# A change to a kernel

A Trainium2 kernel in raw Bass. Each change is traced through the code before it is run; then its result is given, and at the end why.

## The inputs

The reference program's inputs, by name, type and shape:

~~~text
x: float32 [128, 128, 512]
adj: float32 [128, 128]
L0_gnn_Wq: float32 [512, 512]
L0_gnn_bq: float32 [512]
L0_gnn_Wk: float32 [512, 512]
L0_gnn_bk: float32 [512]
L0_gnn_Wv: float32 [512, 512]
L0_gnn_bv: float32 [512]
L0_gnn_Wo: float32 [512, 512]
L0_gnn_bo: float32 [512]
L1_gnn_Wq: float32 [512, 512]
L1_gnn_bq: float32 [512]
L1_gnn_Wk: float32 [512, 512]
L1_gnn_bk: float32 [512]
L1_gnn_Wv: float32 [512, 512]
L1_gnn_bv: float32 [512]
~~~

## The kernel

This version passes the check below.

~~~python
from contextlib import ExitStack
import concourse.bass as bass
from concourse import mybir
F32 = mybir.dt.float32
F32R = mybir.dt.float32r
ALU = mybir.AluOpType
ACT = mybir.ActivationFunctionType
P = 128
NODES = 128
D = 512
H = 8
HD = D // H
NC = D // P
QB = 4
T = QB * NODES
SCALE = 1.0 / 8.0
EPS = 1e-5
SQ = 32
BLK = P // SQ
MASKED = -1000000000.0
BIG = 3.0e38
FIRST = ["k0", "q0", "v0", "o0"]
SECOND = ["k1", "q1", "v1"]
assert HD * 2 == P and NC * 2 == H and QB * NODES == 512
def adj_resnorm_kernel(nc, x_tok, x_feat, adj, wts, biases, out):
    G = x_feat.shape[0]
    with ExitStack() as ctx:
        def sb(name, shape, dt=F32):
            return ctx.enter_context(nc.sbuf_tensor(name, shape, dt))
        def sem(name):
            return ctx.enter_context(nc.semaphore(name))
        x1_tok = nc.dram_tensor("x1_tok", (G, QB, NODES, D), F32, kind="Internal").ap()
        x1_feat = nc.dram_tensor("x1_feat", (G, QB, P, BLK, NC * SQ), F32, kind="Internal").ap()
        w_next = {n: nc.dram_tensor(f"w_next_{n}", (D, D), F32, kind="Internal").ap() for n in SECOND}
        slots = ["k", "q", "v", "o"]
        w_hi = {n: sb(f"w_hi_{n}", [P, NC, D], F32R) for n in slots}
        w_lo = {n: sb(f"w_lo_{n}", [P, NC, D], F32R) for n in slots}
        xt_hi = [sb(f"xt_hi{i}", [P, NC, T], F32R) for i in range(2)]
        xt_lo = [sb(f"xt_lo{i}", [P, NC, T], F32R) for i in range(2)]
        x_raw = [sb(f"x_raw{i}", [P, D]) for i in range(2)]
        q_all = sb("q_all", [P, NC, T])
        k_all = sb("k_all", [P, NC, T])
        v_first = [sb(f"v_first{i}", [P, D]) for i in range(2)]
        v_other = [sb(f"v_other{b}", [P, D]) for b in range(1, QB)]
        prob = [sb(f"prob{b}", [P, 2, NC, NODES]) for b in range(QB)]
        turned = [sb(f"turned{i}", [P, BLK, 2 * NC * SQ]) for i in range(2)]
        prob_t = [sb(f"prob_t{b}", [P, BLK, 2 * NC * SQ]) for b in range(QB)]
        at_hi = [sb(f"at_hi{b}", [P, NC, NODES], F32R) for b in range(QB)]
        at_lo = [sb(f"at_lo{b}", [P, NC, NODES], F32R) for b in range(QB)]
        x_res = [sb(f"x_res{b}", [P, D]) for b in range(QB)]
        x1 = [sb(f"x1_{i}", [P, D]) for i in range(2)]
        x1_turned = [sb(f"x1_turned{i}", [P, D]) for i in range(2)]
        x1_bias = [sb(f"x1_bias{i}", [P, D]) for i in range(2)]
        mask = [sb(f"mask{l}", [P, NODES]) for l in range(2)]
        bo_row = sb("bo_row", [P, D])
        bv1_row = sb("bv1_row", [P, D])
        bq_col = [sb(f"bq_col{l}", [P, NC]) for l in range(2)]
        bk_col = [sb(f"bk_col{l}", [P, NC]) for l in range(2)]
        bv0_col = sb("bv0_col", [P, NC])
        neg_max = [sb(f"neg_max{b}", [P, 2, NC]) for b in range(QB)]
        row_sum = [sb(f"row_sum{b}", [P, 2, NC]) for b in range(QB)]
        inv_sum = [sb(f"inv_sum{b}", [P, 2, NC]) for b in range(QB)]
        norm = sb("norm", [P, QB, 10])
        stats = [norm[:, b, 0:6] for b in range(QB)]
        mean_var = [norm[:, b, 6:8] for b in range(QB)]
        var_eps = [norm[:, b, 8:9] for b in range(QB)]
        rstd = [norm[:, b, 9:10] for b in range(QB)]
        minus_half = sb("minus_half", [P, 1])
        first_raw = x_raw + x1_bias
        landing = [t[:].rearrange("p a b c -> p (a b c)") for t in prob] + \
                  [t[:].rearrange("p a b -> p (a b)") for t in prob_t]
        ring = [ctx.enter_context(nc.psum_tensor(f"ring{i}", [P, 512], F32)) for i in range(8)]
        K_BANK = [7, 4, 5, 6]
        V_BANK = [7, 4, 5, 6]
        w_in = [sem(f"w_in{i}") for i in range(8)]
        w_next_out = sem("w_next_out")
        w_next_in = {n: [sem(f"w_next_in_{n}{h}") for h in range(2)] for n in SECOND}
        w_hi_set = sem("w_hi_set")
        w_lo_set = sem("w_lo_set")
        small_in = sem("small_in")
        consts_set = sem("consts_set")
        mask_step = sem("mask_step")
        bv_split = sem("bv_split")
        bv_wo_done = sem("bv_wo_done")
        bo_set = sem("bo_set")
        raw_in = [sem(f"raw_in{b}") for b in range(QB)]
        x_hi_set = sem("x_hi_set")
        x_lo_set = sem("x_lo_set")
        x_in = [sem(f"x_in{b}") for b in range(QB)]
        x_res_set = sem("x_res_set")
        k_done = sem("k_done")
        q_done = sem("q_done")
        v_done = sem("v_done")
        k_set = sem("k_set")
        q_set = sem("q_set")
        v_set = sem("v_set")
        score_done = sem("score_done")
        masked_set = sem("masked_set")
        exp_set = sem("exp_set")
        inv_set = sem("inv_set")
        norm_set = sem("norm_set")
        turned_set = sem("turned_set")
        prob_t_in = [sem(f"prob_t_in{b}") for b in range(QB)]
        att_done = sem("att_done")
        at_hi_set = sem("at_hi_set")
        at_lo_set = sem("at_lo_set")
        wo_done = sem("wo_done")
        at1_blocks_set = sem("at1_blocks_set")
        at1_in = [sem(f"at1_in{b}") for b in range(QB)]
        sum_set = sem("sum_set")
        stats_set = sem("stats_set")
        mean_set = sem("mean_set")
        eps_set = sem("eps_set")
        rstd_set = sem("rstd_set")
        ln_set = sem("ln_set")
        x1_turned_set = sem("x1_turned_set")
        x1_bias_set = sem("x1_bias_set")
        x1_feat_out = [sem(f"x1_feat_out{i}") for i in range(2)]
        x1_tok_out = [sem(f"x1_tok_out{i}") for i in range(2)]
        y_out = [sem(f"y_out{b}") for b in range(QB)]
        LAST = 2 * G - 1
        N0 = QB * G
        def need(eng, semaphore, value):
            if not isinstance(value, int) or value > 0:
                eng.wait_ge(semaphore, value)
        def half(t, h):
            return t[:, 2 * h:2 * h + 2, :].rearrange("p c n -> p (c n)")
        def features(t, b):
            return t[:, :, b * NODES:(b + 1) * NODES].rearrange("p c (r t) -> p r c t", r=BLK)
        def raw_view(t):
            return t[:].rearrange("p (r c t) -> p r c t", r=BLK, c=NC)
        def layer_of(quad):
            return quad // G if 0 <= quad < 2 * G else None
        def v_of(quad, b):
            return v_first[quad % 2] if b == 0 else v_other[b - 1]
        def score_bank(b, e):
            return ring[2 * b + e][:].rearrange("p (c n) -> p c n", c=NC)
        def by_head(t):
            return t[:].rearrange("p n (e c q) -> p e c n q", e=2, c=NC)
        def raw_of(quad, b):
            return x1[b - 2] if quad >= G + 3 and b >= 2 else x_raw[b % 2]
        blocks1 = x1_bias + x1_turned
        def attention_turned(b):
            return at_lo[b][:].rearrange("p c n -> p (c n)").bitcast(F32).rearrange("p (r c f) -> p r c f", r=BLK, c=NC)
        block = ctx.enter_context(nc.Block())
        @block.sync
        def _(sp):
            def load_weight(n, h, to, landed):
                sp.dma_start(to.rearrange("p (c n) -> p c n", c=2),
                             wts[n].rearrange("(c p) n -> p c n", p=P)[:, 2 * h:2 * h + 2, :]).then_inc(landed, 16)
            def load_next(n, h):
                sp.dma_start(w_lo[n[0]][:, 2 * h:2 * h + 2, :].bitcast(F32),
                             w_next[n].rearrange("(c p) n -> p c n", p=P)[:, 2 * h:2 * h + 2, :]
                             ).then_inc(w_next_in[n][h], 16)
            def load_raw(s, b, layer):
                if layer == 0:
                    src = x_feat[s, b]
                else:
                    src = x1_feat[s - G, b].rearrange("p r k -> p (r k)")
                    sp.wait_ge(x1_feat_out[b % 2], 64 * (2 * (s - G) + b // 2 + 1))
                if s <= G + 2 or s == G + 3 and b < 2:
                    sp.wait_ge(x_lo_set, QB * s + b - 1)
                elif s == G + 3:
                    sp.wait_ge(x1_turned_set, N0)
                    sp.wait_ge(x1_bias_set, N0)
                else:
                    sp.wait_ge(x_lo_set, QB * s + b - 3)
                sp.dma_start(raw_of(s, b)[:], src).then_inc(raw_in[b], 16)
            def load_res(a, b):
                need(sp, ln_set, QB * a + b - 3)
                if a < G:
                    src = x_tok[a, b]
                else:
                    src = x1_tok[a - G, b]
                    sp.wait_ge(x1_tok_out[b % 2], 16 * (2 * (a - G) + b // 2 + 1))
                sp.dma_start(x_res[b][:], src).then_inc(x_in[b], 16)
            def turn_probs(a, b):
                need(sp, att_done, QB * a + b - 3)
                sp.wait_ge(turned_set, 2 * (QB * a + b) + 2)
                for n in range(BLK):
                    sp.dma_start(prob_t[b][:, n], turned[b % 2][n * SQ:(n + 1) * SQ]).then_inc(prob_t_in[b], 16)
            def store_x1(a, b):
                sp.wait_ge(x1_turned_set, QB * a + b + 1)
                to = x1_feat[a, b].rearrange("(f n) r k -> f n r k", n=BLK)
                for r in range(BLK):
                    sp.dma_start(to[:, :, r, :],
                                 x1_turned[b % 2][r * SQ:(r + 1) * SQ, :].rearrange("p (n k) -> p n k", n=BLK)
                                 ).then_inc(x1_feat_out[b % 2], 16)
                sp.wait_ge(x1_bias_set, QB * a + b + 1)
                sp.dma_start(x1_tok[a, b], x1_bias[b % 2][:]).then_inc(x1_tok_out[b % 2], 16)
            def carry_attention(a, b):
                sp.wait_ge(sum_set, QB * a + b - 3)
                sp.wait_ge(at1_blocks_set, QB * (a - G) + b + 1)
                for n in range(BLK):
                    sp.dma_start(attention_turned(b)[:, n].rearrange("p c f -> p (c f)"),
                                 blocks1[b][n * SQ:(n + 1) * SQ].rearrange("p (n k) -> p n k", n=BLK)
                                 ).then_inc(at1_in[b], 16)
            def store_y(a, b):
                sp.wait_ge(ln_set, QB * a + b + 1)
                sp.dma_start(out[a - G, b], blocks1[b][:]).then_inc(y_out[b], 16)
            def finished(f, b):
                if layer_of(f) == 0:
                    store_x1(f, b)
                else:
                    store_y(f, b)
                if f + 1 <= LAST:
                    load_res(f + 1, b)
            def step(s):
                a, f = s - 1, s - 2
                la, lf, nxt = layer_of(a), layer_of(f), layer_of(s + 1)
                early = 4 if s + 1 >= G + 3 else 2
                if nxt is not None:
                    for b in range(early):
                        load_raw(s + 1, b, nxt)
                if la is not None:
                    turn_probs(a, 2)
                if lf is not None:
                    finished(f, 0)
                    finished(f, 1)
                if la is not None:
                    turn_probs(a, 3)
                if nxt is not None:
                    for b in range(early, QB):
                        load_raw(s + 1, b, nxt)
                if lf is not None:
                    finished(f, 2)
                    finished(f, 3)
                if s == G - 1:
                    sp.wait_ge(w_next_out, 16 * 3)
                    sp.wait_ge(k_done, NC * G)
                    for h in range(2):
                        load_next("k1", h)
                if s == G - 1:
                    sp.wait_ge(q_done, NC * G)
                    for h in range(2):
                        load_next("q1", h)
                if s == 0:
                    for n in SECOND:
                        sp.dma_start(w_next[n], wts[n]).then_inc(w_next_out, 16)
                if la == 1:
                    carry_attention(a, 0)
                    carry_attention(a, 1)
                if s <= LAST:
                    turn_probs(s, 0)
                if la == 1:
                    carry_attention(a, 2)
                    carry_attention(a, 3)
                if s <= LAST:
                    turn_probs(s, 1)
                if s == G - 1:
                    sp.wait_ge(v_done, QB * G)
                    for h in range(2):
                        load_next("v1", h)
            sp.dma_start(first_raw[0][:], x_feat[0, 0]).then_inc(raw_in[0], 16)
            sp.dma_start(first_raw[1][:], x_feat[0, 1]).then_inc(raw_in[1], 16)
            load_weight("k0", 0, landing[0], w_in[0])
            sp.dma_start(first_raw[2][:], x_feat[0, 2]).then_inc(raw_in[2], 16)
            sp.dma_start(first_raw[3][:], x_feat[0, 3]).then_inc(raw_in[3], 16)
            load_weight("k0", 1, landing[1], w_in[1])
            for i in range(2, 8):
                load_weight(FIRST[i // 2], i % 2, landing[i], w_in[i])
            for b in range(QB):
                load_res(0, b)
            for s in range(2 * G + 2):
                step(s)
            for b in range(QB):
                sp.wait_ge(y_out[b], 16 * G)
        @block.tensor
        def _(pe):
            def feature_unit(bank, slot, par, m, done):
                cols = slice(m * P, m * P + P)
                for c in range(NC):
                    parts = [(w_hi[slot], xt_hi[par]), (w_hi[slot], xt_lo[par]), (w_lo[slot], xt_hi[par])]
                    for n, (wp, xp) in enumerate(parts):
                        last = pe.matmul(ring[bank][:], wp[:, c, cols], xp[:, c, :],
                                         start=(c == 0 and n == 0), stop=(c == NC - 1 and n == 2))
                last.then_inc(done, 1)
            def token_unit(bank, hi, lo, slot, done):
                for c in range(NC):
                    parts = [(hi(c), w_hi[slot]), (hi(c), w_lo[slot]), (lo(c), w_hi[slot])]
                    for n, (xp, wp) in enumerate(parts):
                        last = pe.matmul(ring[bank][:], xp, wp[:, c, :],
                                         start=(c == 0 and n == 0), stop=(c == NC - 1 and n == 2))
                last.then_inc(done, 1)
            def keys(s, m):
                feature_unit(K_BANK[m], "k", s % 2, m, k_done)
            def queries(s, m):
                feature_unit(m, "q", s % 2, m, q_done)
            def values(s, b):
                tok = slice(b * NODES, (b + 1) * NODES)
                token_unit(V_BANK[b], lambda c: xt_hi[s % 2][:, c, tok], lambda c: xt_lo[s % 2][:, c, tok], "v", v_done)
            def project_out(a, b):
                pe.wait_ge(at_hi_set, QB * a + b + 1)
                pe.wait_ge(at_lo_set, QB * a + b + 1)
                token_unit(b, lambda c: at_hi[b][:, c, :], lambda c: at_lo[b][:, c, :], "o", wo_done)
            def scores(s, b):
                tok = slice(b * NODES, (b + 1) * NODES)
                for c in range(NC):
                    for e in range(2):
                        rows = slice(e * HD, (e + 1) * HD)
                        last = pe.matmul(score_bank(b, e)[:, c, :], q_all[rows, c, tok], k_all[rows, c, tok],
                                         start=True, stop=True)
                        if c == NC - 1:
                            last.then_inc(score_done, 1)
            def attend(a, b):
                pe.wait_ge(prob_t_in[b], 64 * (a + 1))
                pe.wait_ge(v_set, QB * a + b + 1)
                for c in range(NC):
                    for e in range(2):
                        h = 2 * c + e
                        last = pe.matmul(ring[b][e * HD:(e + 1) * HD, c * NODES:(c + 1) * NODES],
                                         v_of(a, b)[:, h * HD:(h + 1) * HD], by_head(prob_t[b])[:, e, c],
                                         start=True, stop=True)
                last.then_inc(att_done, 1)
            def step(s):
                a = s - 1
                lp, la = layer_of(s), layer_of(a)
                first, turn = s == 0, s == G
                if lp is not None:
                    pe.wait_ge(x_hi_set, QB * s + QB)
                    pe.wait_ge(x_lo_set, QB * s + QB)
                    if first or turn:
                        pe.wait_ge(w_hi_set, 2 if first else 10)
                        pe.wait_ge(w_lo_set, 2 if first else 10)
                    for m in range(NC):
                        if m == 0:
                            need(pe, masked_set, 2 * QB * s)
                        else:
                            need(pe, v_set, QB * a + m + 1)
                        keys(s, m)
                    if first or turn:
                        pe.wait_ge(w_hi_set, 4 if first else 12)
                        pe.wait_ge(w_lo_set, 4 if first else 12)
                    for m in range(NC):
                        if s == 1:
                            pe.wait_ge(bo_set, 1)
                        if layer_of(s - 2) == 0:
                            pe.wait_ge(sum_set, QB * (s - 2) + m + 1)
                        elif layer_of(s - 2) == 1:
                            pe.wait_ge(at1_blocks_set, QB * (s - 2 - G) + m + 1)
                        queries(s, m)
                    if first or turn:
                        pe.wait_ge(w_hi_set, 6 if first else 14)
                        pe.wait_ge(w_lo_set, 6 if first else 14)
                    pe.wait_ge(k_set, NC * s + NC)
                    values(s, 0)
                    pe.wait_ge(q_set, NC * s + NC)
                    scores(s, 0)
                    scores(s, 1)
                    scores(s, 2)
                    pe.wait_ge(v_set, QB * s + 1)
                    scores(s, 3)
                if la is not None:
                    for b in range(QB):
                        if lp is not None:
                            pe.wait_ge(masked_set, 2 * QB * s + b + 1)
                        else:
                            pe.wait_ge(at1_blocks_set, QB * (a - 1 - G) + b + 1)
                        attend(a, b)
                if lp is not None:
                    for b in range(1, QB):
                        pe.wait_ge(masked_set, 2 * QB * s + 4 + b)
                        values(s, b)
                if first:
                    pe.wait_ge(bv_split, 2)
                    pe.wait_ge(w_hi_set, 8)
                    pe.wait_ge(w_lo_set, 8)
                    pe.wait_ge(masked_set, 1)
                    token_unit(0, lambda c: at_hi[0][:, c, :], lambda c: at_lo[0][:, c, :], "o", bv_wo_done)
                if la == 0:
                    for b in range(QB):
                        project_out(a, b)
            for s in range(2 * G + 1):
                step(s)
        @block.scalar
        def _(act):
            small = [(bq_col[0], "bq0"), (bk_col[0], "bk0"), (bv0_col, "bv0"), (bq_col[1], "bq1"), (bk_col[1], "bk1")]
            for tile, n in small:
                act.dma_start(tile[:], biases[n + "_col"]).then_inc(small_in, 16)
            for tile, n in ((bo_row, "bo0"), (bv1_row, "bv1")):
                act.dma_start(tile[:], biases[n].rearrange("(a n) -> a n", a=1).to_broadcast([P, D])
                              ).then_inc(small_in, 16)
            for tile in mask:
                act.dma_start(tile[:], adj).then_inc(small_in, 16)
            def first_high(i):
                act.wait_ge(w_in[i], 16)
                act.activation(half(w_hi[FIRST[i // 2][0]], i % 2), landing[i], ACT.Copy).then_inc(w_hi_set, 1)
            def second_high(i):
                n = SECOND[i // 2][0]
                act.wait_ge(w_next_in[SECOND[i // 2]][i % 2], 16)
                act.activation(half(w_hi[n], i % 2), half(w_lo[n], i % 2).bitcast(F32), ACT.Copy).then_inc(w_hi_set, 1)
            def keys_out(s, m):
                act.wait_ge(k_done, NC * s + m + 1)
                need(act, score_done, 2 * QB * s)
                act.activation(k_all[:, m, :].rearrange("p (b j n) -> p b n j", b=QB, n=SQ),
                               ring[K_BANK[m]][:].rearrange("p (b n j) -> p b n j", b=QB, j=BLK),
                               ACT.Identity, bias=bk_col[layer_of(s)][:, m:m + 1]).then_inc(k_set, 1)
            def queries_out(s, m):
                act.wait_ge(q_done, NC * s + m + 1)
                need(act, score_done, 2 * QB * s)
                act.activation(q_all[:, m, :], ring[m][:], ACT.Identity, bias=bq_col[layer_of(s)][:, m:m + 1]
                               ).then_inc(q_set, 1)
            def values_out(s, b):
                act.wait_ge(v_done, QB * s + b + 1)
                need(act, att_done, QB * (s - 1) + b + 1 if b > 0 else QB * (s - 2) + 1)
                act.activation(v_of(s, b)[:], ring[V_BANK[b]][:], ACT.Copy).then_inc(v_set, 1)
            def exps(a, b):
                for i in range(2):
                    act.wait_ge(masked_set, 2 * (QB * a + b) + i + 1)
                    for n in range(NC):
                        last = act.activation(prob[b][:, i, n, :], prob[b][:, i, n, :], ACT.Exp,
                                              bias=neg_max[b][:, i, n:n + 1], scale=-1.0,
                                              accum_out=row_sum[b][:, i, n:n + 1])
                    last.then_inc(exp_set, 1)
            def attention_high(a, b):
                act.wait_ge(att_done, QB * a + b + 1)
                need(act, wo_done, QB * a + b - 3)
                act.activation(at_hi[b][:].rearrange("p c n -> p (c n)"), ring[b][:], ACT.Copy
                               ).then_inc(at_hi_set, 1)
            def step(s):
                a = s - 1
                lp, la = layer_of(s), layer_of(a)
                if lp is not None:
                    for m in range(NC):
                        keys_out(s, m)
                        if s == 0 and m == 1:
                            first_high(4)
                            first_high(5)
                    for m in range(NC):
                        queries_out(s, m)
                    if s == 0:
                        first_high(6)
                        first_high(7)
                    values_out(s, 0)
                    exps(s, 0)
                    exps(s, 1)
                for b in range(QB):
                    if la == 0:
                        attention_high(a, b)
                if lp is not None:
                    exps(s, 2)
                    values_out(s, 1)
                    values_out(s, 2)
                    exps(s, 3)
                    values_out(s, 3)
                if s == G - 1:
                    for i in range(6):
                        second_high(i)
            for i in range(4):
                first_high(i)
            act.wait_ge(small_in, 16 * 9)
            for s in range(2 * G + 1):
                step(s)
        @block.vector
        def _(dve):
            def first_low(i):
                n = FIRST[i // 2][0]
                dve.wait_ge(w_hi_set, i + 1)
                dve.tensor_tensor(half(w_lo[n], i % 2), landing[i], half(w_hi[n], i % 2).bitcast(F32), ALU.subtract
                                  ).then_inc(w_lo_set, 1)
            def second_low(i):
                n = SECOND[i // 2][0]
                dve.wait_ge(w_hi_set, 9 + i)
                dve.tensor_tensor(half(w_lo[n], i % 2), half(w_lo[n], i % 2).bitcast(F32),
                                  half(w_hi[n], i % 2).bitcast(F32), ALU.subtract).then_inc(w_lo_set, 1)
            def x_high(s, b, raw):
                need(dve, v_done, QB * s - QB)
                dve.wait_ge(raw_in[b], 16 * (s + 1))
                dve.tensor_copy(features(xt_hi[s % 2], b), raw_view(raw)).then_inc(x_hi_set, 1)
            def constants():
                dve.wait_ge(small_in, 16 * 9)
                dve.tensor_scalar(mask[0][:], mask[0][:], -1.0, 1.0, ALU.mult, ALU.add).then_inc(mask_step, 1)
                dve.wait_ge(mask_step, 1)
                dve.tensor_scalar(mask[0][:], mask[0][:], MASKED / SCALE, None, ALU.mult).then_inc(mask_step, 1)
                dve.tensor_scalar(mask[1][:], mask[1][:], 0.0, MASKED / SCALE, ALU.is_equal, ALU.mult
                                  ).then_inc(mask_step, 1)
                dve.wait_ge(mask_step, 3)
                wide = bv0_col[:].unsqueeze(2).to_broadcast([P, NC, NODES])
                dve.tensor_copy(at_hi[0][:], wide).then_inc(bv_split, 1)
                dve.wait_ge(bv_split, 1)
                dve.tensor_tensor(at_lo[0][:], wide, at_hi[0][:].bitcast(F32), ALU.subtract).then_inc(bv_split, 1)
            def add_bias_product():
                dve.wait_ge(bv_wo_done, 1)
                dve.tensor_tensor(bo_row[:], ring[0][:], bo_row[:], ALU.add
                                  ).then_inc(bo_set, 1)
            def mask_scores(s, b, layer):
                need(dve, turned_set, 2 * (QB * s + b) - 6)
                for i in range(2):
                    dve.wait_ge(score_done, 2 * (QB * s + b) + i + 1)
                    for n in range(NC):
                        last = dve.tensor_tensor_reduce(prob[b][:, i, n, :], score_bank(b, i)[:, n, :],
                                                        mask[layer][:], -SCALE, BIG, ALU.add, ALU.min,
                                                        neg_max[b][:, i, n:n + 1])
                    last.then_inc(masked_set, 1)
            def invert_sums(a, b):
                for i in range(2):
                    dve.wait_ge(exp_set, 2 * (QB * a + b) + i + 1)
                    dve.reciprocal(inv_sum[b][:, i, :], row_sum[b][:, i, :]).then_inc(inv_set, 1)
            def turn_blocks(a, b):
                if b >= 2:
                    dve.wait_ge(prob_t_in[b - 2], 64 * (a + 1))
                else:
                    need(dve, prob_t_in[b + 2], 64 * a)
                for i in range(2):
                    dve.wait_ge(norm_set, 2 * (QB * a + b) + i + 1)
                    dve.transpose(by_head(turned[b % 2])[:, i],
                                  prob[b][:, i].rearrange("p h (n k) -> p h n k", k=SQ)).then_inc(turned_set, 1)
            def attention_low(a, b):
                dve.wait_ge(at_hi_set, QB * a + b + 1)
                dve.tensor_tensor(at_lo[b][:].rearrange("p c n -> p (c n)"), ring[b][:],
                                  at_hi[b][:].rearrange("p c n -> p (c n)").bitcast(F32), ALU.subtract
                                  ).then_inc(at_lo_set, 1)
            def residual0(a, b):
                dve.wait_ge(wo_done, QB * a + b + 1)
                dve.wait_ge(x_res_set, QB * a + b + 1)
                dve.tensor_tensor(x_res[b][:], ring[b][:], x_res[b][:], ALU.add).then_inc(sum_set, 1)
            def turn_attention(a, b):
                dve.wait_ge(att_done, QB * a + b + 1)
                if a > G:
                    dve.wait_ge(y_out[b], 16 * (a - G))
                elif b < 2:
                    dve.wait_ge(x1_tok_out[b], 16 * 2 * G)
                else:
                    dve.wait_ge(x1_feat_out[b - 2], 64 * 2 * G)
                dve.transpose(blocks1[b][:].rearrange("p (n c f) -> p c n f", n=BLK, c=NC),
                              ring[b][:].rearrange("p (c q n) -> p c n q", c=NC, n=BLK)).then_inc(at1_blocks_set, 1)
            def residual1(a, b):
                dve.wait_ge(at1_in[b], 64 * (a - G + 1))
                dve.wait_ge(x_in[b], 16 * (a + 1))
                total = x_res[b][:].rearrange("p (c r f) -> p r c f", c=NC, r=BLK)
                dve.tensor_tensor(total, attention_turned(b), total, ALU.add).then_inc(sum_set, 1)
            def statistics(a, b):
                done = QB * a + b + 1
                dve.wait_ge(sum_set, done)
                dve.bn_stats(stats[b], x_res[b][:]).then_inc(stats_set, 1)
                dve.wait_ge(stats_set, done)
                dve.bn_aggr(mean_var[b], stats[b]).then_inc(mean_set, 1)
                dve.wait_ge(mean_set, done)
                dve.tensor_scalar(var_eps[b], mean_var[b][:, 1:2], EPS, None, ALU.add).then_inc(eps_set, 1)
            def normalise(a, b):
                done = QB * a + b + 1
                dve.wait_ge(rstd_set, done)
                if a < G:
                    need(dve, x1_turned_set, done - 2)
                    need(dve, x1_bias_set, done - 2)
                    rows = x1[b % 2]
                else:
                    dve.wait_ge(at1_in[b], 64 * (a - G + 1))
                    rows = blocks1[b]
                dve.tensor_scalar(rows[:], x_res[b][:], mean_var[b][:, 0:1], rstd[b],
                                  ALU.subtract, ALU.mult).then_inc(ln_set, 1)
            def turn_x1(a, b):
                dve.wait_ge(ln_set, QB * a + b + 1)
                need(dve, x1_feat_out[b % 2], 64 * (2 * a + b // 2))
                dve.transpose(x1_turned[b % 2][:], x1[b % 2][:]).then_inc(x1_turned_set, 1)
            def finish_start(f, b):
                if layer_of(f) == 0:
                    residual0(f, b)
                else:
                    residual1(f, b)
                statistics(f, b)
            def finish_end(f, b):
                normalise(f, b)
                if layer_of(f) == 0:
                    turn_x1(f, b)
            def step(s):
                a, f = s - 1, s - 2
                lp, la, lf = layer_of(s), layer_of(a), layer_of(f)
                if lf is not None:
                    finish_start(f, 0)
                    finish_start(f, 1)
                if la is not None:
                    invert_sums(a, 3)
                    turn_blocks(a, 2)
                if lf is not None:
                    finish_end(f, 0)
                    finish_end(f, 1)
                    finish_start(f, 2)
                    finish_start(f, 3)
                if la is not None:
                    turn_blocks(a, 3)
                if lf is not None:
                    finish_end(f, 2)
                    finish_end(f, 3)
                if s == 0:
                    first_low(6)
                    first_low(7)
                if s + 1 <= LAST:
                    for b in range(QB):
                        x_high(s + 1, b, raw_of(s + 1, b))
                if lp is not None:
                    mask_scores(s, 0, lp)
                    mask_scores(s, 1, lp)
                    mask_scores(s, 2, lp)
                    invert_sums(s, 0)
                    mask_scores(s, 3, lp)
                    invert_sums(s, 1)
                for b in range(QB):
                    if la == 0:
                        attention_low(a, b)
                    elif la == 1:
                        turn_attention(a, b)
                    if lp is not None and b == 1:
                        turn_blocks(s, 0)
                if lp is not None:
                    turn_blocks(s, 1)
                    invert_sums(s, 2)
                if s == 0:
                    add_bias_product()
                if s == G - 1:
                    for i in range(6):
                        second_low(i)
            for b in range(QB):
                x_high(0, b, first_raw[b])
            for i in range(4):
                first_low(i)
            constants()
            first_low(4)
            first_low(5)
            for s in range(2 * G + 2):
                step(s)
        @block.gpsimd
        def _(pool):
            def x_low(s, b, raw):
                pool.wait_ge(x_hi_set, QB * s + b + 1)
                pool.tensor_tensor(features(xt_lo[s % 2], b), raw_view(raw), features(xt_hi[s % 2], b).bitcast(F32),
                                   ALU.subtract).then_inc(x_lo_set, 1)
            def add_out_bias(a, b):
                pool.wait_ge(x_in[b], 16 * (a + 1))
                pool.tensor_tensor(x_res[b][:], x_res[b][:], bo_row[:], ALU.add).then_inc(x_res_set, 1)
            def normalise_probs(s, b):
                for i in range(2):
                    pool.wait_ge(inv_set, 2 * (QB * s + b) + i + 1)
                    pool.tensor_tensor(prob[b][:, i], prob[b][:, i],
                                       inv_sum[b][:, i, :].unsqueeze(2).to_broadcast([P, NC, NODES]), ALU.mult
                                       ).then_inc(norm_set, 1)
            def inverse_deviation(a, b):
                pool.wait_ge(eps_set, QB * a + b + 1)
                need(pool, ln_set, QB * a + b - 3)
                pool.tensor_tensor(rstd[b], var_eps[b], minus_half[:], ALU.pow).then_inc(rstd_set, 1)
            def add_value_bias(a, b):
                pool.wait_ge(ln_set, QB * a + b + 1)
                need(pool, x1_tok_out[b % 2], 16 * (2 * a + b // 2))
                pool.tensor_tensor(x1_bias[b % 2][:], x1[b % 2][:], bv1_row[:], ALU.add).then_inc(x1_bias_set, 1)
            def step(s):
                a, f = s - 1, s - 2
                lp, la, lf = layer_of(s), layer_of(a), layer_of(f)
                if lf is not None:
                    inverse_deviation(f, 0)
                    inverse_deviation(f, 1)
                if la is not None:
                    normalise_probs(a, 3)
                if lf == 0:
                    add_value_bias(f, 0)
                    add_value_bias(f, 1)
                if lf is not None:
                    inverse_deviation(f, 2)
                    inverse_deviation(f, 3)
                if lf == 0:
                    add_value_bias(f, 2)
                    add_value_bias(f, 3)
                if s + 1 <= LAST:
                    for b in range(QB):
                        x_low(s + 1, b, raw_of(s + 1, b))
                if s == 0:
                    pool.wait_ge(small_in, 16 * 9)
                if s == 1:
                    pool.wait_ge(bo_set, 1)
                if la == 0:
                    for b in range(QB):
                        add_out_bias(a, b)
                if lp is not None:
                    normalise_probs(s, 0)
                    normalise_probs(s, 1)
                    normalise_probs(s, 2)
            pool.memset(minus_half[:], -0.5).then_inc(consts_set, 1)
            pool.wait_ge(consts_set, 1)
            for b in range(QB):
                x_low(0, b, first_raw[b])
            for s in range(2 * G + 2):
                step(s)
def kernel(**inputs):
    import numpy as np
    import concourse.bacc as bacc
    from concourse.bass_utils import run_bass_kernel_spmd
    nc = bacc.Bacc("TRN2", target_bir_lowering=False, num_devices=1)
    x = np.asarray(inputs["x"])
    graphs = x.shape[0]
    quads = graphs // QB
    arrays = {
        "x_tok": np.ascontiguousarray(x.reshape(quads, QB, NODES, D)),
        "x_feat": np.ascontiguousarray(
            x.reshape(quads, QB, BLK, SQ, BLK, NC, SQ).transpose(0, 1, 6, 4, 2, 5, 3).reshape(quads, QB, P, D)),
        "adj": np.ascontiguousarray(
            np.asarray(inputs["adj"]).reshape(NODES, SQ, BLK).transpose(0, 2, 1).reshape(NODES, NODES)),
    }
    names = {"q0": "L0_gnn_Wq", "k0": "L0_gnn_Wk", "v0": "L0_gnn_Wv", "o0": "L0_gnn_Wo",
             "q1": "L1_gnn_Wq", "k1": "L1_gnn_Wk", "v1": "L1_gnn_Wv"}
    for short, name in names.items():
        w = np.asarray(inputs[name])
        if short != "o0":
            w = w.reshape(BLK, NC, SQ, D).transpose(1, 2, 0, 3).reshape(D, D)
        arrays[f"w_{short}"] = np.ascontiguousarray(w)
        bias = np.asarray(inputs[name.replace("_W", "_b")])
        arrays[f"b_{short}"] = np.ascontiguousarray(bias)
        arrays[f"b_{short}_col"] = np.ascontiguousarray(bias.reshape(NC, P).T)
    aps = {n: nc.dram_tensor(n, a.shape, mybir.dt.from_np(a.dtype), kind="ExternalInput").ap()
           for n, a in arrays.items()}
    out = nc.dram_tensor("out", (quads, QB, NODES, D), F32, kind="ExternalOutput").ap()
    adj_resnorm_kernel(nc, aps["x_tok"], aps["x_feat"], aps["adj"], {s: aps[f"w_{s}"] for s in names},
                       {n.replace("b_", "b"): ap for n, ap in aps.items() if n.startswith("b_")}, out)
    result = run_bass_kernel_spmd(nc, [arrays], core_ids=[0])
    return result.results[0]["out"].reshape(graphs, NODES, D)
~~~

## The check

Each version is built for the chip and then run in the instruction-level simulator with its race detector on. The run must end, and the outputs must be finite and agree with the reference within bounds. A version can fail by a data race, a semaphore race, a deadlock, NaN or inf, wrong values, a read of memory that it has not written, or a refusal by the build. The simulator fills memory that was never written with NaN and refuses most reads of bytes that still belong to an earlier tile. The race detector takes semaphore waits and drains, with what follows from them, as order. Queue order serves between TensorE's matmuls and transposes, except in the row-tile case below; on another engine it does not order a compute instruction's write after an earlier compute instruction's read, whatever the distance. It also counts as data races, when nothing orders them, two engines on one PSUM bank and 32-partition quadrant, reads included; two matmuls from different row tiles of one tiling mode into one bank and quadrant; and two Pool instructions in which different Q7 cores both read or both write the same 16 partitions, the cores being counted from each operand's start partition. A wait on an engine's compute instruction covers its earlier compute instructions. Most reads of SBUF or PSUM bytes last written under another tensor's name are refused, padding included.

## Change 1, to the kernel above

~~~diff
--- before.py
+++ after.py
@@ -77,6 +77,7 @@
         w_next_in = {n: [sem(f"w_next_in_{n}{h}") for h in range(2)] for n in SECOND}
         w_hi_set = sem("w_hi_set")
         w_lo_set = sem("w_lo_set")
+        cols_in = sem("cols_in")
         small_in = sem("small_in")
         consts_set = sem("consts_set")
         mask_step = sem("mask_step")
@@ -84,7 +85,9 @@
         bv_wo_done = sem("bv_wo_done")
         bo_set = sem("bo_set")
         raw_in = [sem(f"raw_in{b}") for b in range(QB)]
+        x_hi_act = sem("x_hi_act")
         x_hi_set = sem("x_hi_set")
+        x_lo_first = sem("x_lo_first")
         x_lo_set = sem("x_lo_set")
         x_in = [sem(f"x_in{b}") for b in range(QB)]
         x_res_set = sem("x_res_set")
@@ -118,6 +121,7 @@
         x1_feat_out = [sem(f"x1_feat_out{i}") for i in range(2)]
         x1_tok_out = [sem(f"x1_tok_out{i}") for i in range(2)]
         y_out = [sem(f"y_out{b}") for b in range(QB)]
+        X_BEFORE = -2
         LAST = 2 * G - 1
         N0 = QB * G
         def need(eng, semaphore, value):
@@ -125,6 +129,10 @@
                 eng.wait_ge(semaphore, value)
         def half(t, h):
             return t[:, 2 * h:2 * h + 2, :].rearrange("p c n -> p (c n)")
+        def columns(t, h):
+            return t[:, :, 2 * P * h:2 * P * (h + 1)]
+        def key_landing(h):
+            return landing[h].rearrange("p (c n) -> p c n", c=NC)
         def features(t, b):
             return t[:, :, b * NODES:(b + 1) * NODES].rearrange("p c (r t) -> p r c t", r=BLK)
         def raw_view(t):
@@ -159,12 +167,16 @@
                     src = x1_feat[s - G, b].rearrange("p r k -> p (r k)")
                     sp.wait_ge(x1_feat_out[b % 2], 64 * (2 * (s - G) + b // 2 + 1))
                 if s <= G + 2 or s == G + 3 and b < 2:
-                    sp.wait_ge(x_lo_set, QB * s + b - 1)
+                    if s == 1 and b < 2:
+                        sp.wait_ge(x_lo_set, b // 2 + 1)
+                        sp.wait_ge(x_lo_first, b)
+                    else:
+                        sp.wait_ge(x_lo_set, X_BEFORE + QB * s + b - 1)
                 elif s == G + 3:
                     sp.wait_ge(x1_turned_set, N0)
                     sp.wait_ge(x1_bias_set, N0)
                 else:
-                    sp.wait_ge(x_lo_set, QB * s + b - 3)
+                    sp.wait_ge(x_lo_set, X_BEFORE + QB * s + b - 3)
                 sp.dma_start(raw_of(s, b)[:], src).then_inc(raw_in[b], 16)
             def load_res(a, b):
                 need(sp, ln_set, QB * a + b - 3)
@@ -219,9 +231,6 @@
                     finished(f, 1)
                 if la is not None:
                     turn_probs(a, 3)
-                if nxt is not None:
-                    for b in range(early, QB):
-                        load_raw(s + 1, b, nxt)
                 if lf is not None:
                     finished(f, 2)
                     finished(f, 3)
@@ -230,6 +239,9 @@
                     sp.wait_ge(k_done, NC * G)
                     for h in range(2):
                         load_next("k1", h)
+                if nxt is not None:
+                    for b in range(early, QB):
+                        load_raw(s + 1, b, nxt)
                 if s == G - 1:
                     sp.wait_ge(q_done, NC * G)
                     for h in range(2):
@@ -251,14 +263,27 @@
                     sp.wait_ge(v_done, QB * G)
                     for h in range(2):
                         load_next("v1", h)
+            def load_key_columns(h):
+                sp.dma_start(key_landing(h), columns(wts["k0"].rearrange("(c p) n -> p c n", p=P), h)).then_inc(w_in[h], 16)
             sp.dma_start(first_raw[0][:], x_feat[0, 0]).then_inc(raw_in[0], 16)
             sp.dma_start(first_raw[1][:], x_feat[0, 1]).then_inc(raw_in[1], 16)
-            load_weight("k0", 0, landing[0], w_in[0])
+            load_key_columns(0)
             sp.dma_start(first_raw[2][:], x_feat[0, 2]).then_inc(raw_in[2], 16)
             sp.dma_start(first_raw[3][:], x_feat[0, 3]).then_inc(raw_in[3], 16)
-            load_weight("k0", 1, landing[1], w_in[1])
-            for i in range(2, 8):
+            load_key_columns(1)
+            for tile, n in ((bk_col[0], "bk0"), (bq_col[0], "bq0")):
+                sp.dma_start(tile[:], biases[n + "_col"]).then_inc(cols_in, 16)
+            load_weight("q0", 0, landing[2], w_in[2])
+            load_weight("q0", 1, landing[3], w_in[3])
+            for tile in mask:
+                sp.dma_start(tile[:], adj).then_inc(small_in, 16)
+            for tile, n in ((bv0_col, "bv0"), (bq_col[1], "bq1"), (bk_col[1], "bk1")):
+                sp.dma_start(tile[:], biases[n + "_col"]).then_inc(small_in, 16)
+            for i in range(4, 8):
                 load_weight(FIRST[i // 2], i % 2, landing[i], w_in[i])
+            for tile, n in ((bo_row, "bo0"), (bv1_row, "bv1")):
+                sp.dma_start(tile[:], biases[n].rearrange("(a n) -> a n", a=1).to_broadcast([P, D])
+                             ).then_inc(small_in, 16)
             for b in range(QB):
                 load_res(0, b)
             for s in range(2 * G + 2):
@@ -317,16 +342,22 @@
                 lp, la = layer_of(s), layer_of(a)
                 first, turn = s == 0, s == G
                 if lp is not None:
-                    pe.wait_ge(x_hi_set, QB * s + QB)
-                    pe.wait_ge(x_lo_set, QB * s + QB)
-                    if first or turn:
-                        pe.wait_ge(w_hi_set, 2 if first else 10)
-                        pe.wait_ge(w_lo_set, 2 if first else 10)
+                    pe.wait_ge(x_hi_set, X_BEFORE + QB * s + QB)
+                    pe.wait_ge(x_lo_set, X_BEFORE + QB * s + QB)
+                    if first:
+                        pe.wait_ge(x_hi_act, 2)
+                        pe.wait_ge(x_lo_first, 2)
+                    if turn:
+                        pe.wait_ge(w_hi_set, 10)
+                        pe.wait_ge(w_lo_set, 10)
                     for m in range(NC):
                         if m == 0:
                             need(pe, masked_set, 2 * QB * s)
                         else:
                             need(pe, v_set, QB * a + m + 1)
+                        if first and m % 2 == 0:
+                            pe.wait_ge(w_hi_set, m // 2 + 1)
+                            pe.wait_ge(w_lo_set, m // 2 + 1)
                         keys(s, m)
                     if first or turn:
                         pe.wait_ge(w_hi_set, 4 if first else 12)
@@ -374,14 +405,12 @@
                 step(s)
         @block.scalar
         def _(act):
-            small = [(bq_col[0], "bq0"), (bk_col[0], "bk0"), (bv0_col, "bv0"), (bq_col[1], "bq1"), (bk_col[1], "bk1")]
-            for tile, n in small:
-                act.dma_start(tile[:], biases[n + "_col"]).then_inc(small_in, 16)
-            for tile, n in ((bo_row, "bo0"), (bv1_row, "bv1")):
-                act.dma_start(tile[:], biases[n].rearrange("(a n) -> a n", a=1).to_broadcast([P, D])
-                              ).then_inc(small_in, 16)
-            for tile in mask:
-                act.dma_start(tile[:], adj).then_inc(small_in, 16)
+            def key_high(h):
+                act.wait_ge(w_in[h], 16)
+                act.activation(columns(w_hi["k"], h), key_landing(h), ACT.Copy).then_inc(w_hi_set, 1)
+            def first_x_high(b):
+                act.wait_ge(raw_in[b], 16)
+                act.activation(features(xt_hi[0], b), raw_view(first_raw[b]), ACT.Copy).then_inc(x_hi_act, 1)
             def first_high(i):
                 act.wait_ge(w_in[i], 16)
                 act.activation(half(w_hi[FIRST[i // 2][0]], i % 2), landing[i], ACT.Copy).then_inc(w_hi_set, 1)
@@ -428,9 +457,10 @@
                             first_high(5)
                     for m in range(NC):
                         queries_out(s, m)
+                        if s == 0 and m < 2:
+                            first_high(6 + m)
                     if s == 0:
-                        first_high(6)
-                        first_high(7)
+                        act.wait_ge(small_in, 16 * 7)
                     values_out(s, 0)
                     exps(s, 0)
                     exps(s, 1)
@@ -446,9 +476,13 @@
                 if s == G - 1:
                     for i in range(6):
                         second_high(i)
-            for i in range(4):
-                first_high(i)
-            act.wait_ge(small_in, 16 * 9)
+            first_x_high(1)
+            key_high(0)
+            first_x_high(3)
+            key_high(1)
+            first_high(2)
+            first_high(3)
+            act.wait_ge(cols_in, 16 * 2)
             for s in range(2 * G + 1):
                 step(s)
         @block.vector
@@ -458,6 +492,14 @@
                 dve.wait_ge(w_hi_set, i + 1)
                 dve.tensor_tensor(half(w_lo[n], i % 2), landing[i], half(w_hi[n], i % 2).bitcast(F32), ALU.subtract
                                   ).then_inc(w_lo_set, 1)
+            def key_low(h):
+                dve.wait_ge(w_hi_set, h + 1)
+                dve.tensor_tensor(columns(w_lo["k"], h), key_landing(h), columns(w_hi["k"], h).bitcast(F32), ALU.subtract
+                                  ).then_inc(w_lo_set, 1)
+            def first_x_low(b):
+                dve.wait_ge(x_hi_act, (b + 1) // 2)
+                dve.tensor_tensor(features(xt_lo[0], b), raw_view(first_raw[b]), features(xt_hi[0], b).bitcast(F32),
+                                  ALU.subtract).then_inc(x_lo_first, 1)
             def second_low(i):
                 n = SECOND[i // 2][0]
                 dve.wait_ge(w_hi_set, 9 + i)
@@ -468,7 +510,7 @@
                 dve.wait_ge(raw_in[b], 16 * (s + 1))
                 dve.tensor_copy(features(xt_hi[s % 2], b), raw_view(raw)).then_inc(x_hi_set, 1)
             def constants():
-                dve.wait_ge(small_in, 16 * 9)
+                dve.wait_ge(small_in, 16 * 5)
                 dve.tensor_scalar(mask[0][:], mask[0][:], -1.0, 1.0, ALU.mult, ALU.add).then_inc(mask_step, 1)
                 dve.wait_ge(mask_step, 1)
                 dve.tensor_scalar(mask[0][:], mask[0][:], MASKED / SCALE, None, ALU.mult).then_inc(mask_step, 1)
@@ -586,7 +628,7 @@
                     first_low(6)
                     first_low(7)
                 if s + 1 <= LAST:
-                    for b in range(QB):
+                    for b in range(QB if s > 0 else 2):
                         x_high(s + 1, b, raw_of(s + 1, b))
                 if lp is not None:
                     mask_scores(s, 0, lp)
@@ -594,6 +636,9 @@
                     mask_scores(s, 2, lp)
                     invert_sums(s, 0)
                     mask_scores(s, 3, lp)
+                    if s == 0:
+                        x_high(1, 2, raw_of(1, 2))
+                        x_high(1, 3, raw_of(1, 3))
                     invert_sums(s, 1)
                 for b in range(QB):
                     if la == 0:
@@ -610,10 +655,14 @@
                 if s == G - 1:
                     for i in range(6):
                         second_low(i)
-            for b in range(QB):
-                x_high(0, b, first_raw[b])
-            for i in range(4):
-                first_low(i)
+            x_high(0, 0, first_raw[0])
+            first_x_low(1)
+            x_high(0, 2, first_raw[2])
+            key_low(0)
+            first_x_low(3)
+            key_low(1)
+            first_low(2)
+            first_low(3)
             constants()
             first_low(4)
             first_low(5)
@@ -622,7 +671,7 @@
         @block.gpsimd
         def _(pool):
             def x_low(s, b, raw):
-                pool.wait_ge(x_hi_set, QB * s + b + 1)
+                pool.wait_ge(x_hi_set, X_BEFORE + QB * s + b + 1 if s > 0 else b // 2 + 1)
                 pool.tensor_tensor(features(xt_lo[s % 2], b), raw_view(raw), features(xt_hi[s % 2], b).bitcast(F32),
                                    ALU.subtract).then_inc(x_lo_set, 1)
             def add_out_bias(a, b):
@@ -663,7 +712,7 @@
                     for b in range(QB):
                         x_low(s + 1, b, raw_of(s + 1, b))
                 if s == 0:
-                    pool.wait_ge(small_in, 16 * 9)
+                    pool.wait_ge(small_in, 16 * 7)
                 if s == 1:
                     pool.wait_ge(bo_set, 1)
                 if la == 0:
@@ -675,8 +724,8 @@
                     normalise_probs(s, 2)
             pool.memset(minus_half[:], -0.5).then_inc(consts_set, 1)
             pool.wait_ge(consts_set, 1)
-            for b in range(QB):
-                x_low(0, b, first_raw[b])
+            x_low(0, 0, first_raw[0])
+            x_low(0, 2, first_raw[2])
             for s in range(2 * G + 2):
                 step(s)
 def kernel(**inputs):
~~~

### Trace

1. Diff in order.
- New semaphores `cols_in`, `x_hi_act`, `x_lo_first`; constant `X_BEFORE = -2`; views `columns` ([P,4,256]) and `key_landing` (1024 columns as 4x256).
- `load_raw`: thresholds on `x_lo_set` shifted by -2, with a special case for s=1, b<2.
- SP step: `load_raw(s+1, 2..3)` moves below `finished(f,2)`, `finished(f,3)` and the `k1` reload.
- SP prologue: k0 loads by column halves; bk0/bq0 on `cols_in`; seven small loads on `small_in`, with four weight loads between the fifth and the sixth.
- PE: shifted waits at step start, and key waits per column half.
- ACT: small loads removed; `key_high`, `first_x_high` added; `first_high(6/7)` moved after queries_out 0 and 1; waits for `small_in` 112 and `cols_in` 32.
- DVE: `key_low`, `first_x_low`; `constants` waits 16*5; x_high(1,2), x_high(1,3) moved later; new prologue.
- Pool: shifted waits, x_low(0,0) and x_low(0,2) only, `small_in` 112.

2. Counts of `x_hi_set`. DVE gives 1 for (0,0), 2 for (0,2), then 3..6 for s=1 and 7..10 for s=2. Pool waits `b // 2 + 1` = 1, 2 at s=0 and `X_BEFORE + QB*s + b + 1` = 3..6 at s=1. The conditional expression covers the whole sum, so s=0 gets the right branch. PE waits 2 at s=0, 6 at s=1, and 4s+2 at s=2G-1, which is the last count of that quad. The ACT share is `x_hi_act` 1 and 2. These agree.

3. Counts of `x_lo_set`: Pool gives 1, 2, then 3..6. DVE gives `x_lo_first` 1, 2. Can the load of (1,1) overwrite x_raw1 while ACT reads it? SP waits `x_lo_first` 1; first_x_low(1) waited on `x_hi_act` (1+1)//2 = 1, so both readers are finished. Load (1,0) needs `x_lo_set` 1, after x_low(0,0), itself after x_high(0,0). Load (1,2) waits -2+4+2-1 = 3, which is x_low(1,0), the prior user of x_raw0. Load (2,0) waits 5, x_low(1,2). For s>G+3 the threshold -2+4s+b-3 at b=0 is 4s-5, whereas x_low(s-1,0) has count -2+4(s-1)+1 = 4s-5. Equal.

4. Key column halves. `keys(0,m)` reads columns m*128 to m*128+128. Half 0 covers m=0,1; half 1 covers m=2,3. PE waits `m // 2 + 1` on `w_hi_set` and `w_lo_set`. ACT's order is key_high(0)=1, key_high(1)=2, first_high(2)=3, (3)=4, (4)=5, (5)=6, (6)=7, (7)=8; DVE's low order gives the same numbers. first_low(6) waits 7 and first_low(7) waits 8. Shapes on both sides are [P,4,256], and key_landing is landing[h] viewed in the same order that its DMA fills. `w_hi` is read under its own name with a bitcast, as fp32 of the same width.

5. Does mask_scores(0,0) overwrite prob0 while key_low(0) reads it on the same engine? It waits for `score_done`, and PE passed `w_lo_set` 2 and 4 before the scores. Closed. landing 4/5 are released through the wait for 6 before values. For landing 6/7, turn_probs(0,2) waits for later DVE transposes that cover first_low(7), which itself waited for ACT.

6. Deadlock over the moved work at step 0. DVE reaches x_high(1,2) after masks 0..3 and invert_sums(0,0). The latter needs exps(0,0), which needs values_out(0,0), `small_in` 112 and the masks, nothing from Pool's x_low(1,2). Pool then runs x_low(1,2), (1,3) and normalise_probs(0,0), which turn_blocks(0,0) needs later. SP's load (1,2) needs count 3, supplied by x_high(1,0) and x_low(1,0), before all that. No cycle. `first_high(6)` after queries_out(0,0) needs q_done 1 and its own `w_in` load; PE's queries need weights up to 4.

7. SP's move at s=G-1: k_done NC*G requires keys(G-1), whose inputs were loaded a step earlier. finished(f,2) needs DVE's finish_end(f,2), which precedes x_high(s+1,2) in DVE's step. The raw load is not needed by either wait. No cycle.

8. Small loads. SP issues mask0, mask1, bv0, bq1, bk1 on `small_in`, then landing 4..7 on `w_in`, then
`for tile, n in ((bo_row, "bo0"), (bv1_row, "bv1")):` also `.then_inc(small_in, 16)`. There is no wait between the fifth and sixth of these. So seven transfers may be in flight, giving 112 in total. ACT and Pool wait for 112, the full sum. DVE waits `dve.wait_ge(small_in, 16 * 5)` = 80. Must those 80 come from the first five? The Trainium skill's "DMA: Bandwidth & Descriptors" says completion is not FIFO per issuing engine, each engine's completion increments land independently, and in-flight DMAs sharing a semaphore can fill one another's count. Thus 80 can include shares of bo_row or bv1_row while adj has not wholly landed in `mask[0]`.

9. Could something else order them? The four intermediate weight loads wait on nothing, and SP's first wait is later, in step(0). Before constants, DVE waits on `raw_in`, `w_hi_set` and `x_hi_act`, none of which gates bo_row's issue or proves the masks landed. Nothing closes it. DVE's next line reads and writes `mask[0]`, then bv0_col is read, so the same hole is also a possible data race; the cause is the ambiguous wait.

10. `cols_in` has two loads and is waited at 32, the full count; `w_in[i]` has one load each; sound. add_bias_product reads bo_row: DVE has by then waited on `exp_set`, from ACT after its `small_in` 112. bq_col[1] and bk_col[1] are covered by ACT's 112. x1_bias as first_raw[2], [3] is rewritten only at s=2 after `ln_set`, long after first_x_low(3). first_x_high is an ACT copy with three free dims, like keys_out's output. Legal.

11. Weighing: the counts, views and moved work hold. The fault is the DVE wait at 80 on a semaphore with 112 possible in flight, present on every schedule as an unordered set of increments. The unordered read of mask0 is its consequence and ranks second. The forecast is a semaphore race on `small_in`.

Verdict before the run: it fails with a semaphore race (chance of passing: 10 in 100).

### Result

The version failed with a semaphore race.

~~~text
SemaphoreRace: DVE (I-27022) waits for semaphore $118 small_in >= 80, which can be met by SP (I-62) (incremented it to 16), SP (I-63) (incremented it to 32), SP (I-64) (incremented it to 48), SP (I-65) (incremented it to 64), SP (I-66) (incremented it to 80) and also by SP (I-64) (incremented it to 48), SP (I-65) (incremented it to 64), SP (I-66) (incremented it to 80), SP (I-71) (incremented it to 96), SP (I-72) (incremented it to 112): on hardware the wait may pass after either.
~~~

## Trying a fix

Step 8 found it: `small_in >= 80` can be met by SP I-62 to I-66, or without I-62 and I-63, the two mask loads, by I-64 to I-66 plus I-71 and I-72, the `bo_row` and `bv1_row` loads. Those rows need their own semaphore.

~~~diff
--- before.py
+++ after.py
@@ -80,4 +80,5 @@
         cols_in = sem("cols_in")
         small_in = sem("small_in")
+        rows_in = sem("rows_in")
         consts_set = sem("consts_set")
         mask_step = sem("mask_step")
@@ -284,5 +285,5 @@
             for tile, n in ((bo_row, "bo0"), (bv1_row, "bv1")):
                 sp.dma_start(tile[:], biases[n].rearrange("(a n) -> a n", a=1).to_broadcast([P, D])
-                             ).then_inc(small_in, 16)
+                             ).then_inc(rows_in, 16)
             for b in range(QB):
                 load_res(0, b)
@@ -461,5 +462,6 @@
                             first_high(6 + m)
                     if s == 0:
-                        act.wait_ge(small_in, 16 * 7)
+                        act.wait_ge(small_in, 16 * 5)
+                        act.wait_ge(rows_in, 16 * 2)
                     values_out(s, 0)
                     exps(s, 0)
@@ -713,5 +715,5 @@
                         x_low(s + 1, b, raw_of(s + 1, b))
                 if s == 0:
-                    pool.wait_ge(small_in, 16 * 7)
+                    pool.wait_ge(rows_in, 16 * 2)
                 if s == 1:
                     pool.wait_ge(bo_set, 1)
~~~

`small_in` now ends at 80, so the waits of DVE and ACT at 80 need all five loads. `rows_in` ends at 32, awaited by ACT and Pool. DVE reads `bo_row` after `exp_set` from ACT, which follows that wait; Pool reads both rows after its own. A leftover 112 would hang, but both are replaced. The remaining risk is a second fault in the moved prologue or loads, where the recounted thresholds and reuse waits agree. Chance of passing: 88 in 100.

The patched version passed the check.

The pass confirms that the five `small_in` loads and the two `rows_in` loads, each awaited in full, leave no race that the check finds; the patched version was not run on a chip. It cures the fault and takes nothing back. Pool's wait, followed by `norm_set`, already orders DVE's read of `bo_row`, and ACT itself reads neither row.

## Why change 1 failed

The deciding rule comes from the message and a skill page: a wait below the total of the DMA loads in flight on one semaphore can be met by different loads, because completion is not FIFO per issuing engine. Before the change, nine loads raised `small_in` and each wait asked for `16 * 9`, so only the full set met it.

A chip could be harmed too: the Trainium skill's "DMA: Bandwidth & Descriptors" reports stale data when DMAs in flight share one semaphore. Here DVE could read a `mask` that has not landed (not run).

The trace in hindsight. The trace's forecast was right, and step 8 decided it. The message confirms both the wait and the alternative set with the last two increments. Step 9 named a possible data race on `mask[0]` and `bv0_col` from the same hole; the message does not report it, and the patched version lacks it, since there only the five loads raise `small_in`. Of the steps that bear on the repair, step 10 holds: DVE reaches `bo_row` after `exp_set`, from ACT after its wait.

To carry over. When a wait is lowered to a part of a semaphore's DMA increments, check that every increment it does not count is ordered after the wait or after the increments it counts. A group of loads with neither order needs its own semaphore, unless the wait is raised to the total; give each reader of that group a path from a wait for the whole group.
